# A change to a kernel

A Trainium2 kernel in Tile for eight cores. Each change is traced through the code before it is run; then its result is given, and at the end why.

## The reference

~~~python
import numpy as np
import jax
import jax.numpy as jnp
def _softmax(x, axis=-1):
    return jax.nn.softmax(x, axis=axis)
def _gelu(x):
    return jax.nn.gelu(x, approximate=True)
def _silu(x):
    return jax.nn.silu(x)
def _sigmoid(x):
    return jax.nn.sigmoid(x)
def _layernorm(x, axis=-1, eps=1e-05):
    m = jnp.mean(x, axis=axis, keepdims=True)
    v = jnp.var(x, axis=axis, keepdims=True)
    return (x - m) / jnp.sqrt(v + eps)
def _scatter_add(tgt, idx, src, axis=0):
    return tgt.at[idx].add(src)
def _segment_sum(src, seg, n):
    return jax.ops.segment_sum(src, seg, n)
kernel_name = 'mk_adj_resnorm_d2_adj_r2_a623fd'
def setup_float32(seed: int=0):
    np.random.seed(seed)
    _w = jnp.asarray
    def _rec_inputs():
        import jax
        import jax.numpy as jnp
        _gk = jax.random.key(0)
        x = -0.000929 + 1 * jax.random.normal(jax.random.fold_in(_gk, 1), (8192, 64), jnp.float32)
        _a = jax.random.bernoulli(jax.random.fold_in(_gk, 2), 0.000488281, (8192, 8192))
        _a = jnp.logical_or(_a, jnp.swapaxes(_a, -1, -2))
        _a = jnp.logical_or(_a, jnp.eye(8192, dtype=bool))
        _af = _a.astype(jnp.float32)
        adj = _af
        return (x, adj)
    x, adj = _rec_inputs()
    def _L0_gnn_setup():
        import jax, jax.numpy as jnp
        import numpy as np
        N, D_IN, D_OUT = (8192, 64, 64)
        AVG_DEG = 32.0
        L2_EPS = 1e-12
        key = jax.random.key(0)
        kx, ka, kw, kb = jax.random.split(key, 4)
        X = jax.random.normal(kx, (N, D_IN), dtype=jnp.float32)
        adj = (jax.random.uniform(ka, (N, N)) < AVG_DEG / N).astype(jnp.float32)
        bound = 1.0 / np.sqrt(2 * D_IN)
        W = jax.random.uniform(kw, (2 * D_IN, D_OUT), dtype=jnp.float32, minval=-bound, maxval=bound)
        b = jax.random.uniform(kb, (D_OUT,), dtype=jnp.float32, minval=-bound, maxval=bound)
        return {'X': X, 'adj': adj, 'W': W, 'b': b}
    _L0_gnn_all = _L0_gnn_setup()
    _L0_gnn_in = {k: v for k, v in _L0_gnn_all.items() if k in ('W', 'b')}
    del _L0_gnn_all
    def _L1_gnn_setup():
        import jax, jax.numpy as jnp
        import numpy as np
        N = 8192
        F = 64
        O = 64
        key = jax.random.key(0)
        k1, k2, k3 = jax.random.split(key, 3)
        features = jax.random.normal(k1, (N, F), dtype=jnp.float32)
        adj = jax.random.uniform(k2, (N, N), dtype=jnp.float32)
        W = jax.random.normal(k3, (O, 2 * F), dtype=jnp.float32)
        return {'features': features, 'adj': adj, 'W': W}
    _L1_gnn_all = _L1_gnn_setup()
    _L1_gnn_in = {k: v for k, v in _L1_gnn_all.items() if k in ('W',)}
    del _L1_gnn_all
    return {'x': x, 'adj': adj, 'L0_gnn_W': _L0_gnn_in['W'], 'L0_gnn_b': _L0_gnn_in['b'], 'L1_gnn_W': _L1_gnn_in['W']}
def reference_float32(x, adj, L0_gnn_W, L0_gnn_b, L1_gnn_W):
    import jax
    import jax.numpy as jnp
    def _L0_gnn_ref(X, adj, W, b):
        import jax, jax.numpy as jnp
        import numpy as np
        N, D_IN, D_OUT = (8192, 64, 64)
        AVG_DEG = 32.0
        L2_EPS = 1e-12
        deg = jnp.clip(jnp.sum(adj, axis=1, keepdims=True) + 1.0, 1.0, None)
        h_neigh = (adj @ X + X) / deg
        concat = jnp.concatenate([X, h_neigh], axis=1)
        z = concat @ W + b
        out = jax.nn.relu(z)
        norm = jnp.linalg.norm(out, axis=1, keepdims=True)
        return out / jnp.maximum(norm, L2_EPS)
    def _L1_gnn_ref(features, adj, W):
        import jax, jax.numpy as jnp
        import numpy as np
        N = 8192
        F = 64
        O = 64
        deg = jnp.sum(adj, axis=1, keepdims=True)
        neigh = adj @ features / (deg + 1.0)
        data = jnp.concatenate([features, neigh], axis=-1)
        return data @ W.T
    x = _layernorm(x + _L0_gnn_ref(x, adj, L0_gnn_W, L0_gnn_b), axis=-1)
    x = _layernorm(x + _L1_gnn_ref(x, adj, L1_gnn_W), axis=-1)
    return x
_drawn_inputs = setup_float32
def setup_float32(seed=0):
    import zlib
    import numpy as np
    out = dict(_drawn_inputs(seed))
    spreads = {}
    factors = {'L0_gnn_b': 2.874}
    for name, (base, spread) in spreads.items():
        noise = np.random.default_rng([zlib.crc32(name.encode()), seed]).standard_normal(out[name].shape)
        drawn = base * np.exp(spread * noise) if base else spread * noise
        out[name] = jnp.asarray(drawn.astype(out[name].dtype))
    for name, factor in factors.items():
        out[name] = (out[name] * factor).astype(out[name].dtype)
    return out
def setup_inputs():
    return {k: jnp.asarray(v).astype(jnp.bfloat16) for k, v in setup_float32(0).items()}
def reference(**inputs):
    out = reference_float32(**{k: v.astype(jnp.float32) for k, v in inputs.items()})
    return jax.tree.map(lambda v: v.astype(jnp.bfloat16), out)
~~~

## The kernel

This version passes the check below.

~~~python
from concourse import mybir, masks
import concourse.bass as bass
from concourse.libnrt import PhysicalAddress, get_dma_mask_from_physical, logical_to_physical_core_id
def input_shard_spec():
    return {"adj": (("core_a", "core_b", "hbm"), None), "x": (("core_a", "core_b", "hbm"), None)}
def kernel(tc, ins, outs):
    nc = tc.nc
    bf, f32 = mybir.dt.bfloat16, mybir.dt.float32
    OP = mybir.AluOpType
    AF = mybir.ActivationFunctionType
    x, adj, W0, b0, W1 = (ins[k] for k in ("x", "adj", "L0_gnn_W", "L0_gnn_b", "L1_gnn_W"))
    out = outs[0]
    GROUPS = [list(range(8))]
    NB = 32
    adj_r = adj[:, :].rearrange("(hr g i l) (a c) -> hr l g a i c", hr=2, g=4, i=32, l=4, a=4)
    adj_v = adj[:, :].rearrange("(hr gp g i l) (a s h c) -> hr l h gp a i g s c", hr=2, gp=2, g=2, i=32, l=4, a=4, s=2, h=2)
    x_v = x[:, :].rearrange("(h p l) f -> p h (l f)", h=2, p=128)
    out_v = out[:, :].rearrange("(c h p l) f -> h p c (l f)", c=8, h=2, p=128)
    ENG = {mybir.EngineType.DVE, mybir.EngineType.PE, mybir.EngineType.Activation, mybir.EngineType.Pool, mybir.EngineType.SP}
    with (
        tc.tile_pool(name="const", bufs=1) as cp,
        tc.tile_pool(name="ld", bufs=5) as lp,
        tc.tile_pool(name="adjT", bufs=1) as ap_,
        tc.tile_pool(name="work", bufs=3) as wp,
        tc.tile_pool(name="pset", bufs=1, space=bass.MemoryType.PSUM) as pset,
        tc.tile_pool(name="pacc", bufs=2, space=bass.MemoryType.PSUM) as pacc,
        tc.tile_pool(name="pm", bufs=2, space=bass.MemoryType.PSUM) as pm,
    ):
        xo = cp.tile([128, 8, 64], bf, name="xo")
        w0s = cp.tile([64, 2, 64], bf, name="w0s")
        w1r = cp.tile([64, 128], bf, name="w1r")
        bias = cp.tile([128, 64], bf, name="bias")
        nc.sync.dma_start(out=xo[:].rearrange("p (h l) f -> p h (l f)", h=2), in_=x_v)
        nc.scalar.dma_start(out=w0s[:], in_=W0[:, :].rearrange("(t k) n -> k t n", t=2))
        eps = cp.tile([128, 1], f32, name="eps")
        warm = cp.tile([128, 1], f32, name="warm")
        nc.vector.memset(eps[:], 1e-5)
        nc.scalar.activation(out=warm[:], in_=eps[:], func=AF.Sqrt)
        nc.scalar.dma_start(out=bias[:], in_=b0[None, :].to_broadcast([128, 64]))
        nc.scalar.dma_start(out=w1r[:], in_=W1[:, :])
        yall = [cp.tile([128, 8, 64], bf, name=f"ya{k}") for k in range(8)]
        xw = cp.tile([128, 8, 8, 65], bf, name="xw")
        og = [cp.tile([128, 8, 256], bf, name=f"og{h}") for h in range(2)]
        xwo = cp.tile([128, 8, 65], bf, name="xwo")
        z0 = cp.tile([128, 8, 64], f32, name="z0")
        d2 = cp.tile([128, 8], f32, name="d2")
        e2 = cp.tile([128, 8], f32, name="e2")
        identb = cp.tile([128, 128], bf, name="identb")
        identf = cp.tile([128, 128], f32, name="identf")
        zero = cp.tile([128, 128], bf, name="zero")
        w1c = cp.tile([64, 2, 64], f32, name="w1c")
        ob = [cp.tile([128, 4, 64], bf, name=f"ob{h}") for h in range(2)]
        ms_cm = tc.manual_schedule(engines=ENG)
        ms_cm.__enter__()
        masks.make_identity(nc, identb[:])
        masks.make_identity(nc, identf[:])
        cc_cm = tc.collective(replica_groups=GROUPS, shared_outs=[y[:] for y in yall] + [xw[:], og[0][:], og[1][:]], sems=11)
        cc = cc_cm.__enter__()
        nc.gpsimd.memset(xwo[:, :, 64:65], 1.0)
        nc.vector.memset(zero[:], 0.0)
        xto_p = pset.tile([64, 8, 128], bf, name="xto_p", tag="s0")
        xto = cp.tile([64, 8, 128], bf, name="xto")
        for k in range(8):
            nc.tensor.transpose(out=xto_p[:, k, :], in_=xo[:, k, :], identity=identb[:])
        nc.scalar.copy(out=xto[:, 0:4, :], in_=xto_p[:, 0:4, :])
        nc.vector.tensor_copy(out=xto[:, 4:8, :], in_=xto_p[:, 4:8, :])
        zo_p = [pset.tile([128, 8, 64], f32, name=f"zo_p{t}", tag=f"s{1 + t}") for t in range(2)]
        for t in range(2):
            for k in range(8):
                nc.tensor.matmul(out=zo_p[t][:, k, :], lhsT=xto[:, k, :], rhs=w0s[:, 1 - t, :], start=True, stop=True)
        nc.scalar.copy(out=xwo[:, 0:4, 0:64], in_=zo_p[0][:, 0:4, :])
        nc.vector.tensor_copy(out=xwo[:, 4:8, 0:64], in_=zo_p[0][:, 4:8, :])
        inc = cc.remote_dma_broadcast_einops(
            xw[:].rearrange("p e k f -> p (e k f)"), xwo[:].rearrange("p k f -> p (k f)"), remote_sem=cc.sems[8],
            repeat="R (m e) f -> S (R m) (e f)", sizes={"e": 8},
        )
        cc.wait_inc(cc.sems[8], inc, acquire=[xw[:]])
        def setup2():
            nc.vector.tensor_tensor(
                out=z0[:], in0=zo_p[1][:], in1=bias[:].unsqueeze(1).to_broadcast([128, 8, 64]), op=OP.add
            )
            wcen = cp.tile([64, 2, 64], f32, name="wcen")
            st, mv = cp.tile([64, 2, 6], f32, name="wst"), cp.tile([64, 2, 2], f32, name="wmv")
            w1p = pm.tile([64, 2, 64], f32, name="w1p", tag="m")
            nc.vector.tensor_copy(out=wcen[:, 0, :], in_=w1r[:, 64:128])
            nc.vector.tensor_tensor(out=wcen[:, 1, :], in0=w1r[:, 0:64], in1=identf[0:64, 0:64], op=OP.add)
            for t in range(2):
                nc.vector.bn_stats(out=st[:, t, :], in_=wcen[:, t, :])
            for t in range(2):
                nc.vector.bn_aggr(out=mv[:, t, :], in_=st[:, t, :])
            for t in range(2):
                nc.vector.tensor_scalar(out=wcen[:, t, :], in0=wcen[:, t, :], scalar1=mv[:, t, 0:1], scalar2=None, op0=OP.subtract)
            for t in range(2):
                nc.tensor.transpose(out=w1p[:, t, :], in_=wcen[:, t, :], identity=identf[0:64, 0:64])
            nc.scalar.copy(out=w1c[:], in_=w1p[:])
            for j in range(4):
                acc2.append(pset.tile([128, 512], f32, name=f"acc2{j}", tag=f"s{j}"))
                nc.tensor.matmul(out=acc2[j][:, 0:128], lhsT=zero[:], rhs=zero[:], start=True, stop=False, skip_group_check=True)
        acc2 = []
        def a2(rb):
            return acc2[rb // 2][:, 64 * (rb % 2):64 * (rb % 2) + 64]
        adjT = [ap_.tile([128, NB, 128], f32, name=f"aT{k}") for k in range(8)]
        aTb = [
            t[:].rearrange("p t i -> p (t i)").bitcast(bf).rearrange("p (t i two) -> p t i two", t=NB, two=2) for t in adjT
        ]
        st8 = [dict() for _ in range(8)]
        def wt(rb, name, shape, dt=f32):
            st8[rb][name] = wp.tile(shape, dt, name=name)
            return st8[rb][name]
        def load_t(rb, j):
            A = lp.tile([128, 2, 2, 256], f32, name="A")
            if rb < 7 or j < 2:
                nc.sync.dma_start(out=A[:].rearrange("p g s c -> p (g s c)").bitcast(bf), in_=adj_r[rb // 4, rb % 4, j])
            else:
                for g in range(2):
                    for c in range(2):
                        nc.sync.dma_start(out=A[:, g, c].bitcast(bf), in_=adj_v[rb // 4, rb % 4, j - 2, 1][:, :, g, c])
            st8[rb][j] = A
        def tr(rb, j, half):
            A = st8[rb][j]
            if rb < 7 or j < 2:
                nc.vector.transpose(
                    out=adjT[rb][:, 16 * half:16 * half + 16, 32 * j:32 * j + 32].rearrange("p t (s m) -> p t s m", s=2),
                    in_=A[:].rearrange("p s h (m t) -> h p t s m", t=16)[half],
                )
            else:
                t0 = 16 * (j - 2) + 8 * half
                nc.vector.transpose(
                    out=adjT[rb][:, t0:t0 + 8, 64:128].rearrange("p t (g i) -> p t g i", g=2),
                    in_=A[:].rearrange("p g s (m t) -> p t g (s m)", t=16)[:, 8 * half:8 * half + 8],
                )
        def cols(rb, k, e):
            return aTb[rb][:, 16 * (k // 4) + 2 * e + k % 4 // 2, :, k % 2]
        def l1(rb, h, lo=0, hi=8):
            if (h, lo) == (0, 0):
                st8[rb]["acc"] = pacc.tile([128, 65], f32, name="acc")
                nc.tensor.matmul(out=st8[rb]["acc"][:], lhsT=identb[:], rhs=xwo[:, rb, :], start=True, stop=False)
            acc = st8[rb]["acc"]
            for e in range(lo, hi):
                for k in range(4 * h, 4 * h + 4):
                    nc.tensor.matmul(
                        out=acc[:], lhsT=cols(rb, k, e), rhs=xw[:, e, k, :], start=False, stop=(k == 7 and e == 7)
                    )
        def ln_a0(rb):
            d1 = wt(rb, "d1", [128, 1])
            nc.vector.tensor_scalar(out=d1[:], in0=st8[rb]["acc"][:, 64:65], scalar1=1.0, scalar2=None, op0=OP.max)
        def ln_a(rb, fast):
            acc, d1 = st8[rb]["acc"], st8[rb]["d1"]
            z, zr = wt(rb, "z", [128, 64]), wt(rb, "zr", [128, 64])
            sq, ss, rn = wt(rb, "sq", [128, 64]), wt(rb, "ss", [128, 1]), wt(rb, "rn", [128, 1])
            nc.vector.scalar_tensor_tensor(out=z[:], in0=z0[:, rb, :], scalar=d1[:], in1=acc[:, 0:64], op0=OP.mult, op1=OP.add)
            nc.scalar.activation(out=zr[:], in_=z[:], func=AF.Relu)
            if fast:
                nc.vector.scalar_tensor_tensor(out=sq[:], in0=z[:], scalar=0.0, in1=z[:], op0=OP.max, op1=OP.mult, accum_out=ss[:])
            else:
                nc.scalar.activation(out=sq[:], in_=zr[:], func=AF.Square, accum_out=ss[:])
            nc.scalar.activation(out=rn[:], in_=ss[:], func=AF.Sqrt)
            nc.scalar.copy(out=d2[:, rb:rb + 1], in_=acc[:, 64:65])
            nc.gpsimd.tensor_scalar(out=e2[:, rb:rb + 1], in0=d2[:, rb:rb + 1], scalar1=d2[:, rb:rb + 1], scalar2=1e-5, op0=OP.mult, op1=OP.mult)
        def ln_n(rb):
            n = wt(rb, "n", [128, 1])
            nc.vector.scalar_tensor_tensor(
                out=n[:], in0=st8[rb]["d1"][:], scalar=1e-12, in1=st8[rb]["rn"][:], op0=OP.mult, op1=OP.max
            )
        def ln_b(rb):
            s = st8[rb]
            u, n, e1 = wt(rb, "u", [128, 64]), s["n"], wt(rb, "e1", [128, 1])
            nc.vector.scalar_tensor_tensor(out=u[:], in0=xo[:, rb, :], scalar=n[:], in1=s["zr"][:], op0=OP.mult, op1=OP.add)
            nc.vector.tensor_scalar(out=e1[:], in0=n[:], scalar1=n[:], scalar2=1e-5, op0=OP.mult, op1=OP.mult)
        def ln_c(rb):
            s = st8[rb]
            st, rs = wt(rb, "st", [128, 6]), wt(rb, "rs", [128, 1])
            nc.vector.bn_stats(out=st[:], in_=s["u"][:].unsqueeze(2).to_broadcast([128, 64, 2]))
            nc.scalar.activation(out=rs[:], in_=st[:, 2:3], func=AF.Sqrt, scale=1.0 / 64, bias=s["e1"][:])
        def ln_d(rb):
            nc.vector.reciprocal(out=st8[rb]["rs"][:], in_=st8[rb]["rs"][:])
        def pe_t(rb):
            ut_p = pm.tile([64, 128], f32, name="ut_p", tag="m")
            nc.tensor.transpose(out=ut_p[:], in_=st8[rb]["u"][:], identity=identf[:])
            st8[rb]["ut_p"] = ut_p
        def act_ut(rb):
            ut, ut_p = wt(rb, "ut", [64, 128]), st8[rb]["ut_p"]
            nc.scalar.copy(out=ut[:], in_=ut_p[:])
        def pe_y(rb):
            y_p = pm.tile([128, 64], f32, name="y_p", tag="m")
            nc.tensor.matmul(out=y_p[:], lhsT=st8[rb]["ut"][:], rhs=w1c[:, 0, :], start=True, stop=True)
            st8[rb]["y_p"] = y_p
        def send_y(rb):
            y_p = st8[rb]["y_p"]
            ymine = wt(rb, "ymine", [128, 64], bf)
            nc.scalar.activation(out=ymine[:], in_=y_p[:], func=AF.Copy, scale=st8[rb]["rs"][:])
            ya = yall[rb]
            inc = cc.remote_dma_broadcast_einops(
                ya[:].rearrange("p e f -> p (e f)"), ymine[:], remote_sem=cc.sems[rb],
                repeat="R (m e) f -> S (R m) (e f)", sizes={"e": 8},
            )
            cc.wait_inc(cc.sems[rb], inc, acquire=[ya[:]])
        def pe_s0(rb):
            rd = wt(rb, "rd", [128, 1])
            nc.gpsimd.tensor_scalar(out=rd[:], in0=st8[rb]["rs"][:], scalar1=d2[:, rb:rb + 1], scalar2=None, op0=OP.mult)
        def pe_s1(rb):
            s_p = pm.tile([128, 64], f32, name="s_p", tag="m")
            nc.tensor.matmul(out=s_p[:], lhsT=st8[rb]["ut"][:], rhs=w1c[:, 1, :], start=True, stop=True)
            st8[rb]["s_p"] = s_p
        def act_own(rb):
            s_p = st8[rb]["s_p"]
            own = wt(rb, "own", [128, 64], bf)
            nc.scalar.activation(out=own[:], in_=s_p[:], func=AF.Copy, scale=st8[rb]["rd"][:])
        def pe_s2(rb):
            nc.tensor.matmul(out=a2(rb), lhsT=identb[:], rhs=st8[rb]["own"][:], start=False, stop=False, skip_group_check=True)
        def l2(k, rb):
            for e in range(8):
                nc.tensor.matmul(
                    out=a2(rb), lhsT=cols(rb, k, e), rhs=yall[k][:, e, :],
                    start=False, stop=(k == 7 and e == 7), skip_group_check=True,
                )
        for rb in range(8):
            for g in range(4):
                load_t(rb, g)
        pid = nc.sync.partition_id()
        def run(kq):
            for k, q in kq:
                l2(k, q)
        done = set()
        NORM = [6, 10, 14, 17, 21, 25, 29]
        SLOT = 46
        WAIT = 3
        def todo(s, wait):
            return [
                (k, q) for k in range(7) for q in range(8)
                if (k, q) not in done and s >= NORM[k] + 2 + wait and s >= 4 * q + (3 if q < 7 else 2 + k // 4)
            ]
        def pairs(r):
            done.update(r)
            run(r)
        left = 0
        for s in range(31):
            t, j = divmod(s, 4)
            left = SLOT + min(0, left)
            at = {d: [p for p in range(7) if NORM[p] + d == s] for d in range(4)}
            tr(t, j, 0)
            for p in at[0]:
                ln_a0(p)
            for p in at[1]:
                ln_n(p)
            for p in at[2]:
                ln_c(p)
                act_ut(p)
            tr(t, j, 1)
            for p in at[0]:
                ln_a(p, False)
            for p in at[1]:
                ln_b(p)
            for p in at[2]:
                ln_d(p)
            if s == 2:
                setup2()
            for p in at[2]:
                pe_y(p)
                send_y(p)
                pe_s0(p)
                pe_s1(p)
                act_own(p)
                left -= 14
            if t < 7 and j == 3:
                l1(t, 0)
                l1(t, 1)
                left -= 64
            if t == 7 and j == 2:
                l1(t, 0)
                left -= 32
            r = todo(s, WAIT)[:max(0, left // 8)]
            left -= 8 * len(r)
            tail = r[-1:] if at[1] else []
            pairs(r[:len(r) - len(tail)])
            for p in at[1]:
                pe_t(p)
                left -= 4
            pairs(tail)
            for p in at[3]:
                pe_s2(p)
        tr(7, 3, 0)
        ln_c(6)
        act_ut(6)
        l1(7, 1, 0, 4)
        tr(7, 3, 1)
        ln_d(6)
        pe_y(6)
        send_y(6)
        pe_s0(6)
        l1(7, 1, 4, 8)
        ln_a0(7)
        ln_a(7, True)
        r = todo(31, 0)
        pairs(r[:6])
        pe_s1(6)
        act_own(6)
        ln_n(7)
        ln_b(7)
        ln_c(7)
        ln_d(7)
        pe_s0(7)
        pairs(r[6:10])
        pe_t(7)
        act_ut(7)
        pairs(r[10:12])
        pe_y(7)
        send_y(7)
        pe_s1(7)
        act_own(7)
        pe_s2(6)
        pairs(r[12:])
        pe_s2(7)
        run([(7, q) for q in range(8)])
        n2 = [dict() for _ in range(4)]
        def stat(j):
            s = n2[j]
            s["st"] = cp.tile([128, 2, 3], f32, name=f"st2{j}")
            s["rs"] = cp.tile([128, 2], f32, name=f"rs2{j}")
            s["nb"] = cp.tile([128, 2], f32, name=f"nb2{j}")
            nc.vector.bn_stats(
                out=s["st"][:].rearrange("p h c -> p (h c)"), in_=acc2[j][:, 0:128].rearrange("p (h f) -> p f h", h=2)
            )
            for h in range(2):
                nc.scalar.activation(
                    out=s["rs"][:, h:h + 1], in_=s["st"][:, h, 2:3], func=AF.Sqrt, scale=1.0 / 64,
                    bias=e2[:, 2 * j + h:2 * j + h + 1],
                )
        def norm(j):
            s = n2[j]
            nc.vector.reciprocal(out=s["rs"][:], in_=s["rs"][:])
            if j < 3:
                nc.vector.scalar_tensor_tensor(
                    out=s["nb"][:], in0=s["st"][:, :, 1], scalar=-1.0, in1=s["rs"][:], op0=OP.mult, op1=OP.mult
                )
            for h in range(2):
                o = ob[j // 2][:, 2 * (j % 2) + h, :]
                if h == 0 or j == 3:
                    nc.vector.tensor_scalar(
                        out=o, in0=a2(2 * j + h), scalar1=s["st"][:, h, 1:2], scalar2=s["rs"][:, h:h + 1],
                        op0=OP.subtract, op1=OP.mult,
                    )
                else:
                    nc.scalar.activation(
                        out=o, in_=a2(2 * j + h), func=AF.Identity, scale=s["rs"][:, h:h + 1], bias=s["nb"][:, h:h + 1]
                    )
        def send(h):
            for arm in tc.SwitchCoreId([mybir.EngineType.Pool], n=128):
                rank = arm.logical % 8
                dst = logical_to_physical_core_id(arm.logical - rank)
                to = PhysicalAddress.from_phys(dst)
                mask = get_dma_mask_from_physical(int(arm) % 128, dst)
                cc.remote_dma(
                    og[h][:, rank, :], ob[h][:].rearrange("p a f -> p (a f)"), remote_sem=cc.sems[9 + h],
                    pid=to.pnc, routing_id=to.rid, dma_engine_mask=mask,
                )
                if rank == 0:
                    total = sum(
                        bin(get_dma_mask_from_physical(logical_to_physical_core_id(arm.logical + r), dst)).count("1")
                        for r in range(8)
                    )
                    cc.wait_inc(cc.sems[9 + h], total, acquire=[og[h][:]])
        stat(0)
        stat(1)
        norm(0)
        stat(2)
        norm(1)
        send(0)
        stat(3)
        norm(2)
        norm(3)
        send(1)
        cc_cm.__exit__(None, None, None)
        ms_cm.__exit__(None, None, None)
        with tc.If(pid == 0):
            for h in range(2):
                nc.sync.dma_start(out=out_v[h], in_=og[h][:])
~~~

## The check

Each version is built for the chip and then run in the instruction-level simulator with its race detector on. The run must end, and the outputs must be finite and agree with the reference within bounds. A version can fail by a data race, a semaphore race, a deadlock, NaN or inf, wrong values, a read of memory that it has not written, or a refusal by the build. The simulator fills memory that was never written with NaN and refuses most reads of bytes that still belong to an earlier tile. Tile gives a tile its slot at its first write; tiles of one tag take their slots in the order in which the code first writes them, while other ready work may be reordered; a deadlock over slots is found when the kernel is built.

## Change 1, to the kernel above

~~~diff
--- before.py
+++ after.py
@@ -222,46 +222,45 @@
             for k, q in kq:
                 l2(k, q)
         done = set()
-        NORM = [6, 10, 14, 17, 21, 25, 29]
+        SLOW, FAST = (0, 1, 3, 3, 4, 5), (0, 1, 2, 2, 3, 4)
+        STEPS = [[h + d for d in (SLOW if p < 4 else FAST)] for p, h in enumerate((13, 19, 27, 34, 43, 50, 58))]
+        SENT = [st[5] // 2 for st in STEPS]
         SLOT = 46
         WAIT = 3
         def todo(s, wait):
             return [
                 (k, q) for k in range(7) for q in range(8)
-                if (k, q) not in done and s >= NORM[k] + 2 + wait and s >= 4 * q + (3 if q < 7 else 2 + k // 4)
+                if (k, q) not in done and s >= SENT[k] + wait and s >= 4 * q + (3 if q < 7 else 2 + k // 4)
             ]
         def pairs(r):
             done.update(r)
             run(r)
+        def dve(step):
+            for p in range(7):
+                for j in range(6):
+                    if step == STEPS[p][j]:
+                        (ln_a0, lambda p: ln_a(p, p >= 4), ln_n, ln_b, ln_c, ln_d)[j](p)
+                        if j == 3 and p < 6:
+                            pe_t(p)
+                        if j == 4 and p < 6:
+                            act_ut(p)
         left = 0
         for s in range(31):
             t, j = divmod(s, 4)
             left = SLOT + min(0, left)
-            at = {d: [p for p in range(7) if NORM[p] + d == s] for d in range(4)}
-            tr(t, j, 0)
-            for p in at[0]:
-                ln_a0(p)
-            for p in at[1]:
-                ln_n(p)
-            for p in at[2]:
-                ln_c(p)
-                act_ut(p)
-            tr(t, j, 1)
-            for p in at[0]:
-                ln_a(p, False)
-            for p in at[1]:
-                ln_b(p)
-            for p in at[2]:
-                ln_d(p)
+            for half in range(2):
+                tr(t, j, half)
+                dve(2 * s + half)
             if s == 2:
                 setup2()
-            for p in at[2]:
-                pe_y(p)
-                send_y(p)
-                pe_s0(p)
-                pe_s1(p)
-                act_own(p)
-                left -= 14
+            for p in range(6):
+                if s == SENT[p]:
+                    pe_y(p)
+                    send_y(p)
+                    pe_s0(p)
+                    pe_s1(p)
+                    act_own(p)
+                    left -= 18
             if t < 7 and j == 3:
                 l1(t, 0)
                 l1(t, 1)
@@ -269,29 +268,26 @@
             if t == 7 and j == 2:
                 l1(t, 0)
                 left -= 32
+            for p in range(6):
+                if s == SENT[p] + 1:
+                    pe_s2(p)
             r = todo(s, WAIT)[:max(0, left // 8)]
             left -= 8 * len(r)
-            tail = r[-1:] if at[1] else []
-            pairs(r[:len(r) - len(tail)])
-            for p in at[1]:
-                pe_t(p)
-                left -= 4
-            pairs(tail)
-            for p in at[3]:
-                pe_s2(p)
+            pairs(r)
         tr(7, 3, 0)
-        ln_c(6)
+        dve(62)
+        pe_t(6)
         act_ut(6)
         l1(7, 1, 0, 4)
-        tr(7, 3, 1)
-        ln_d(6)
         pe_y(6)
         send_y(6)
         pe_s0(6)
+        tr(7, 3, 1)
         l1(7, 1, 4, 8)
         ln_a0(7)
         ln_a(7, True)
         r = todo(31, 0)
+        r.sort(key=lambda kq: (kq[0] == 6, kq))
         pairs(r[:6])
         pe_s1(6)
         act_own(6)
@@ -311,6 +307,7 @@
         pe_s2(6)
         pairs(r[12:])
         pe_s2(7)
+        assert len(done) == 56
         run([(7, q) for q in range(8)])
         n2 = [dict() for _ in range(4)]
         def stat(j):
~~~

### Trace

1. Hunks in order.
- `NORM` becomes `STEPS`/`SENT`, a table in half-steps; `todo` now tests `SENT[k] + wait`.
- New `dve(step)` dispatches ln_a0, ln_a, ln_n, ln_b, ln_c, ln_d, plus `pe_t`/`act_ut` for p < 6. It touches work tags d1, z, zr, sq, ss, rn, n, u, e1, st, rs, ut and PSUM tag "m".
- `ln_a` takes the fast branch for p >= 4.
- The main loop calls `tr` then `dve(2 * s + half)`. The send block moves to `s == SENT[p]`, and `pe_s2` moves to `SENT[p] + 1`, ahead of `pairs`.
- Tail: `dve(62)`, `pe_t(6)`, `act_ut(6)`; `tr(7, 3, 1)` moves behind `pe_s0(6)`; `r` is sorted.
- `assert len(done) == 56`.

2. The table by hand, in the order (a0, a, n, b, c, d):
- p0: 13, 14, 16, 16, 17, 18, SENT 9.
- p1: 19, 20, 22, 22, 23, 24, SENT 12.
- p2: 27, 28, 30, 30, 31, 32, SENT 16.
- p3: 34, 35, 37, 37, 38, 39, SENT 19.
- p4: 43, 44, 45, 45, 46, 47, SENT 23.
- p5: 50, 51, 52, 52, 53, 54, SENT 27.
- p6: 58, 59, 60, 60, 61, 62, SENT 31.

The loop covers steps 0 to 61, and `dve(62)` supplies `ln_d(6)`. Every one of the 42 entries is therefore called once. Equal steps (16, 16) run j = 2 before j = 3, so n is written before ln_b reads it.

3. Does each `ln_a0(p)` find its accumulator complete? `l1(t, 0)` and `l1(t, 1)` are issued at s = 4t+3: 3, 7, 11, 15, 19, 23, 27. The heads fall at s = 6, 9, 13, 17, 21, 25, 29. Each is at least two iterations later, so `st8[p]["acc"]` exists and is read after its writer.

4. Can "acc", with two buffers, run into a slot cycle? The last reads of acc(p) are in `ln_a(p)`: the z operation on Vector and the d2 copy on Scalar. They come at s = 7, 10, 14, 17, 22, 25, 29. acc(2) is first written at s = 11, after 7; acc(3) at 15, after 10; acc(4) at 19, after 14; acc(5) at 23, after 17; acc(6) at 27, after 22; acc(7) at 30, after 25. Every release precedes the claim in program order. No cycle forms.

5. PSUM tag "m", two slots. At s = 2, w1p is written and copied. For p0, ut_p is written at step 16 and read by `act_ut` at step 17, both in s = 8; y_p and s_p follow at s = 9. s_p reuses ut_p's slot, whose reader is already issued. For p4, ut_p comes at step 45 (s = 22) and `act_ut` at 46 (s = 23), before the send block of s = 23. For p5, steps 52 and 53 are both in s = 26, with the send at 27. No two blocks interleave. In the tail, ut_p(6), y_p(6), s_p(6), ut_p(7), y_p(7), s_p(7) each have the reader ahead of the claim two places later. The pools total 4 + 2 + 2 = 8 banks, unchanged, which matches the eight banks in the Trainium skill's PSUM page.

6. Is `rs` ready at the send? For p0, `ln_d` is at step 18, the first half of s = 9, and the send block is later in s = 9. For p3 (39) and p4 (47), it is in the second half of s = 19 and 23, still ahead of the block. For p6, `ln_c` is at step 61 and `ln_d` in `dve(62)`, both before `send_y(6)`. The copy ut exists before each `pe_y`, through j == 4 for p < 6 and explicitly for p = 6 and p = 7. The in-place reciprocal precedes both readers, `send_y` and `pe_s0`.

7. Work tags with three buffers. The longest life is own: written at SENT[p], read by `pe_s2(p)` at SENT[p]+1. own(0) is read at s = 10, while own(3) is written at s = 19. own(3) is read at s = 20, and own(6) is written in the tail. d1(p) lives from its head to ln_n, three half-steps; ut lives to `pe_s1`. For p = 6, ut(6) is read by `pe_s1(6)` after `ln_a(7)`, while ut(7) takes a different slot. No claim precedes the release three tiles back.

8. Fast branch for p = 4, 5, 6: `scalar_tensor_tensor(... op0=OP.max, op1=OP.mult, accum_out=ss[:])` on SBUF z. It gives max(z,0)*z, the squared ReLU, and its sum reaches ss in f32. zr still comes from the Scalar Relu, which ln_b reads. Both inputs are the same full-partition tile, so the Trainium skill's hang for inputs starting in different quadrants cannot apply.

9. ln_n now stands directly before ln_b on Vector, with n used as a pointer scalar. Could it be stale? The Trainium skill's Vector page says the drain does not protect such a read and a semaphore does. n is a pool tile, so the dependency through n is tracked and the framework emits the wait. This closes.

10. `todo` and the received data. `l2(k, q)` reads `yall[k]`, whose only writers are the broadcasts of `send_y(k)`, acquired by `cc.wait_inc(cc.sems[k], inc, acquire=[ya[:]])`. In the loop k = 0 starts at s >= 12 (sent at 9), k = 3 at 22 (sent at 19), k = 5 at 30 (sent at 27). k = 6 would need s >= 34, so it comes only in the tail, after `send_y(6)`. Each sems[k] gets one broadcast and one wait, so a later increment cannot meet an earlier wait.

11. Could the cores wait on each other for ever? Every core issues its broadcast k before its wait k. The inputs of send k are all earlier in the same order, and `pe_s0` behind the wait feeds only `act_own`, which no send k needs. `send_y(k+1)` needs wait k done, which needs only the peers' sends k. This is a chain, not a loop.

12. adjT row block 7. `l1(7, 1, 0, 4)` reads index 16 + 2e + {0,1}, e = 0..3, so 16..23, written by `tr(7, 3, 0)` (t0 = 16). `l1(7, 1, 4, 8)` reads 24..31, written by `tr(7, 3, 1)` (t0 = 24). The latter moved but still stands before that call. Pairs (k >= 4, 7) need s >= 31, so the tail; pairs (k < 4, 7) may run at s = 30 on indices 0..15, done by `tr(7, 2, *)` above. The A slots have no later claimant.

13. acc2. `pe_s2(0)` comes at s = 10, after the clearing matmul of setup2 at s = 2. It uses start=False, as do all l2 calls, so nothing clears a shared bank again. `pe_s2` covers 0..5 at s = 10, 13, 17, 20, 24, 28, and 6 and 7 in the tail: each once.

14. The assert: `todo(31, 0)` admits every k, since SENT[6] = 31, and every q, since q = 7 needs 30 or 31 and q = 6 needs 27. The slices [:6], [6:10], [10:12], [12:] cover r whatever its length, giving 7 × 8 = 56. The sort leaves the k-major order unchanged. `dve` has its own j and p, so the caller's j survives for `if t < 7 and j == 3`.

15. Weighing: no fault was found in order, slots, values or operands. The riskiest new access is the tail's `l1(7, 1, 4, 8)` behind the moved transpose, closed by `tr(7, 3, 1)` standing directly before it. Next is `send_y(6)` reading rs, closed by `dve(62)`. The forecast is that the version passes.

Verdict before the run: it passes the check (chance of passing: 92 in 100).

### Result

The version passed the check.

## Why change 1 passed

A near version gave wrong values:

~~~text
AssertionError: relative error 1.041121e-01 > 2e-2
assert 0.10411209523022977 < 0.02
~~~

From that version to this one (the hunks that bear on the fault; 2 others are left out):

~~~diff
--- before.py
+++ after.py
@@ -223,6 +223,6 @@
                 l2(k, q)
         done = set()
-        NORM = [13, 20, 28, 36, 44, 51]
-        STEPS = [[h, h + 1, h + 3, h + 4, h + 5, h + 6] for h in NORM] + [[59, 60, 61, 62, 63, 64]]
+        SLOW, FAST = (0, 1, 3, 3, 4, 5), (0, 1, 2, 2, 3, 4)
+        STEPS = [[h + d for d in (SLOW if p < 4 else FAST)] for p, h in enumerate((13, 19, 27, 34, 43, 50, 58))]
         SENT = [st[5] // 2 for st in STEPS]
         SLOT = 46
@@ -315,4 +308,5 @@
         pairs(r[12:])
         pe_s2(7)
+        assert len(done) == 56
         run([(7, q) for q in range(8)])
         n2 = [dict() for _ in range(4)]
~~~

The change is most exposed in the count of layer-2 terms. Every product for k < 7 goes through `todo`, and the last call is `todo(31, 0)`, so block 6 qualifies only if `SENT[6]` is at most 31. The new table gives p = 6 the steps 58, 59, 60, 60, 61, 62, so `SENT[6]` is 62 // 2 = 31, and all 7 × 8 = 56 pairs enter `done`. The line `assert len(done) == 56` would stop the trace of the kernel otherwise.

In the near version the last row was `[[59, 60, 61, 62, 63, 64]]`, so `SENT[6]` was 32. The test `s >= SENT[k] + wait` then read 31 >= 32, and the eight pairs (6, q) were never issued. `send_y(6)` still broadcast, but `yall[6]` was multiplied into no accumulator. Each output row lost the neighbours of one block in eight: finite numbers, complete synchronisation, and the printed relative error 0.104 against 2e-2.

The message names no block; the attribution rests on this count. The deciding rule comes from the code: a filter over a list silently drops what never meets its bound.

The trace in hindsight. The forecast was right. Step 14 decided it: "SENT[6] = 31" makes `todo(31, 0)` admit k = 6, exactly where the near version fails by one.

Step 11 is too wide in "send_y(k+1) needs wait k done" and false in "`pe_s0` behind the wait": `cc.wait_inc` by default only declares the gain and holds no engine; later accesses of `yall[k]` wait, and `send_y(k+1)` itself makes none, but PE keeps the written order, so a send waits for the arrivals where an `l2(k, q)` stands ahead of its `pe_y`, as `l2(3, 0)` at s = 22 stands ahead of `pe_y(4)` at s = 23. Its conclusion of no cycle stands.

Step 7 is false in "The longest life is own": in the loop own spans one iteration, two half-steps, while d1 spans three for p < 4. The step's "three half-steps" for d1 is itself false for p >= 4, where `FAST` puts ln_n two half-steps after the head. The slot conclusion stands.

The pass settles the moved transpose in the simulator only, and the order of slots of tag "m" when the kernel is built; a chip run is not run.

To carry over. When a change rewrites a schedule table that feeds a filter choosing accumulation terms, evaluate the filter's final call for the last entry and count the issued terms against the full number.
